# A change to a kernel

A Trainium2 kernel in raw Bass. Each change is traced through the code before it is run; then its result is given, and at the end why.

## The inputs

The reference program's inputs, by name, type and shape:

~~~text
x: float32 [3125, 128]
src: int32 [103125]
dst: int32 [103125]
L0_gnn_Wl1: float32 [128, 128]
L0_gnn_bl1: float32 [128]
L0_gnn_Wr1: float32 [128, 128]
L0_gnn_Wl2: float32 [128, 128]
L0_gnn_bl2: float32 [128]
L0_gnn_Wr2: float32 [128, 128]
L1_gnn_W_self: float32 [128, 128]
L1_gnn_b_self: float32 [128]
L1_gnn_W_neigh: float32 [128, 128]
L1_gnn_b_neigh: float32 [128]
L2_gnn_W_neigh1: float32 [128, 128]
L2_gnn_W_self1: float32 [128, 128]
L2_gnn_b_self1: float32 [128]
L2_gnn_W_neigh2: float32 [128, 128]
L2_gnn_W_self2: float32 [128, 128]
L2_gnn_b_self2: float32 [128]
L2_gnn_W_neigh3: float32 [128, 128]
L2_gnn_W_self3: float32 [128, 128]
L2_gnn_b_self3: float32 [128]
L3_gnn_Wq: float32 [128, 128]
L3_gnn_bq: float32 [128]
L3_gnn_Wk: float32 [128, 128]
L3_gnn_bk: float32 [128]
L3_gnn_Wv: float32 [128, 128]
L3_gnn_bv: float32 [128]
L3_gnn_Wo: float32 [128, 128]
L3_gnn_bo: float32 [128]
L3_gnn_gamma1: float32 [128]
L3_gnn_beta1: float32 [128]
L3_gnn_gamma2: float32 [128]
L3_gnn_beta2: float32 [128]
~~~

## The kernel

This version passes the check below. Parts that the changes do not touch are left out, as marked.

~~~python
from contextlib import ExitStack
import concourse.bass as bass
from concourse import mybir
F32 = mybir.dt.float32
BF16 = mybir.dt.bfloat16
I32 = mybir.dt.int32
ALU = mybir.AluOpType
ACT = mybir.ActivationFunctionType
AX = mybir.AxisListType
ENG = mybir.EngineType
P = 128
N = 3125
E = 103125
D = 128
H = 8
DH = D // H
NT = -(-N // P)
NP = NT * P
NA = 3136
# ... lines 20 to 25 left out
GC = 4
GS = 6
GE = GC * GS * P
DT = 7
# ... lines 30 to 36 stand in the diff
LOWEST = 0.006737946999085467
QW = 42
QE = 8 * P
QN = GE // QE
# ... lines 41 to 46 left out
PEELED = 5
# ... lines 48 to 51 left out
PARTS = 3
YW = PARTS * D
# ... lines 54 to 56 left out
S_IN = (1, 2, 3, 4, 5, 6)
# ... lines 58 to 68 left out
class Num:
    def __init__(self, c, k=None, m=2):
        self.c, self.k, self.m = c, k, m
    def __add__(self, n):
        return Num(self.c + n, self.k, self.m)
    def __sub__(self, n):
        return self + -n
    def value(self, scale=1):
        return self.c * scale if self.k is None else self.k * (self.m * scale) + self.c * scale
    def slot(self, n=2):
        return self.c % n
    def count(self, engine, sem, held=None):
        if self.c > 0:
            engine.wait_ge(sem, self.value())
            if held is not None:
                engine.sem_inc(held, 1)
    def landed(self, engine, sems, held=None):
        if self.c >= 0:
            n = len(sems)
            turn = (self.c // n + 1) * 16
            engine.wait_ge(sems[self.slot(n)], turn if self.k is None else self.k * (self.m // n * 16) + turn)
            if held is not None:
                engine.sem_inc(held, 1)
class Chain:
    def __init__(self, engine, sem):
        self.engine, self.sem, self.steps, self.turned = engine, sem, 0, 0
# ... lines 95 to 102 left out
    def step(self, ins):
        self.start(ins)
        self.settle()
# ... lines 106 to 113 left out
def over_tiles(chain, step, lag, peeled=PEELED):
    for dt in range(peeled):
        before = chain.steps
# ... lines 117 to 123 left out
def over_tiles_ending(chain, step, lag, peeled=PEELED):
    for dt in range(peeled):
        before = chain.steps
# ... lines 127 to 133 left out
def peeled(p):
    return PEELED_LAST if p == 6 else PEELED
def exists(dt, lag):
    assert lag < PEELED
# ... lines 138 to 141 left out
def nth(passes, p, dt):
    return dt + NT * passes.index(p)
# ... lines 144 to 146 left out
def program(nc, t):
    with ExitStack() as ctx:
# ... lines 149 to 152 left out
        v.s = [dram(f"self_term{i}", (NP, D)) for i in range(2)]
        v.x = [dram(f"residual{i}", (NP, D)) for i in range(3)]
        v.h = dram("attention_input", (NP, D))
        v.kv = dram("keys_values", (NP, 2 * D))
        v.query_parts = dram("query_parts", (NP, YW), BF16)
        v.kt = dram("key_parts_turned", (NT * PARTS * P, P), BF16)
        v.qt = dram("query_parts_turned", (PARTS * P, DN), BF16)
        v.dense_counts = dram("dense_counts", (NP, DN), BF16)
        v.rel_rows = dram("group_rel_rows", (NC * P,), BF16)
        v.rel_cols = dram("group_rel_cols", (P, NC))
        v.ident = ctx.enter_context(nc.sbuf_tensor("ident", [P, P], F32))
        v.y_table = dram("y_table", (NP, YW), BF16)
        v.q_table = dram("q_table", (NP, D))
        v.totals = dram("totals", (NP, TW))
        v.odd = ctx.enter_context(nc.sbuf_tensor("odd_edges", [1, 1], I32))
        v.bases = ctx.enter_context(nc.sbuf_tensor("group_bases", [1, LEAD + NG + 4], I32))
        v.first_index = ctx.enter_context(nc.sbuf_tensor("first_index", [P, (GS - 1) * GC], I32))
# ... lines 170 to 176 stand in the diff
        with nc.If(odd < 1):
            dense_layers(nc, t, v, counts)
            attention(nc, t, v, counts)
        with nc.Else():
            dense_layers(nc, t, v, counts, by_edge=True)
            attention_by_edge(nc, t, v, counts)
class Room:
    def __init__(self, whole, start=0):
        self.whole, self.at = whole, start
    def take(self, name, shape, dt=F32):
        size = 1
        for n in shape[1:]:
            size *= n
        units = size * (1 if dt == BF16 else 2)
        piece = self.whole[0:shape[0], self.at:self.at + units]
        self.at += units + -units % 16
        assert self.at <= NT * NA + D, name
        piece = piece if dt == BF16 else piece.bitcast(dt)
        names = "abcd"[:len(shape) - 1]
        return piece.rearrange(f"p ({' '.join(names)}) -> p {' '.join(names)}", **dict(zip(names[1:], shape[2:])))
def phase(nc, stack, tag="", clear=False):
    handles = []
    def sb(name, shape, dt=F32):
        return stack.enter_context(nc.sbuf_tensor(name + tag, shape, dt))
    def ps(name, n):
        return [stack.enter_context(nc.psum_tensor(f"{name}{i}{tag}", [P, 512], F32)) for i in range(n)]
    def sem(name):
        if not clear:
            return stack.enter_context(nc.semaphore(name + tag))
        handles.append(nc.alloc_semaphore(name + tag))
        return handles[-1]
# ... lines 208 to 213 left out
def build_counts(nc, t, v, counts):
# ... lines 215 to 217 left out
    with ExitStack() as ctx:
        sb, ps, sem = phase(nc, ctx, "_build", clear=True)
# ... lines 220 to 246 left out
        words, ends = counts[:, :].bitcast(F32), (0, 3584, 10752, 30208, (NT * NA + D) // 2)
# ... lines 248 to 263 left out
        cols = counts[:, 0:NT * NA].rearrange("p (t n) -> p t n", n=NA)
# ... lines 265 to 275 left out
        held = sem("held")
        block = ctx.enter_context(nc.Block())
# ... lines 278 to 302 left out
        def _(pool):
# ... lines 304 to 334 left out
            def differences(g):
# ... lines 336 to 338 left out
                nc.gpsimd.tensor_tensor(square[:, g.slot(), :, :].rearrange("p (h c) n -> p h c n", h=2)[:, :, 0:BY_POOL, :],
                                        place.unsqueeze(1).unsqueeze(1).to_broadcast([P, 2, BY_POOL, P]),
                                        lows.unsqueeze(3).to_broadcast([P, 2, BY_POOL, P]), ALU.subtract).then_inc(diff_ready, 1)
# ... lines 342 to 350 left out
        def _(dve):
# ... lines 352 to 355 left out
            nc.vector.scalar_tensor_tensor(start_i[:, :], start_f[:, :], float(NA - WP), start_f[:, :], ALU.min, ALU.min).then_inc(start_ready, 1)
# ... lines 357 to 360 left out
            nc.vector.tensor_tensor(col_rel[:, :], dst_cols[:, :], col_base[:, :], ALU.subtract).then_inc(rel_ready, 1)
# ... lines 362 to 366 left out
            nc.vector.tensor_tensor(row_rel[:, :, :], dst_rows[:, :, :], row_base[:, :].unsqueeze(2).to_broadcast([P, CR, P]),
                                    ALU.subtract).then_inc(rel_ready, 1)
            chain.step(nc.vector.tensor_tensor(gap[:, :], v.bases[:, LEAD + 1:LEAD + NG + 1], v.bases[:, LEAD:LEAD + NG], ALU.subtract))
# ... lines 370 to 372 left out
            chain.step(nc.vector.tensor_scalar(gap_flag[:, 2:3], base_row[:, LEAD + NG + 4:LEAD + NG + 5], float(DN), None, ALU.is_ge))
# ... lines 374 to 383 left out
            for n in range(2):
                chain.step(nc.vector.tensor_tensor(pairs[0][:, :, n:n + 1], pairs[1][:, :, n:n + 1], pairs[2][:, :, 0:1], ALU.subtract))
# ... lines 386 to 411 left out
            def turn(k, last=False, flag=False):
                for j in range(UB // GB):
# ... lines 414 to 418 left out
                    _, first = nc.values_load_multi_w_load_instructions(
                        pair_starts[:, :, bass.ds(k * (UB // 2) + j * (GB // 2), GB // 2), 0], engines=(ENG.DVE,), min_val=0,
                        max_val=NA - WP, skip_runtime_bounds_check_because="bounded above by the min, below by the node numbers")
                    for i in range(GB):
# ... lines 423 to 425 left out
                        window = cols[:, :, bass.ds(first[i % 2 * (GB // 2) + i // 2], WP)]
# ... lines 427 to 464 left out
            def step(g):
                two_squares(g + 1)
                one_hot(g)
                other_squares(g + 1)
# ... lines 469 to 500 left out
def dense_layers(nc, t, v, counts, by_edge=False):
    RING = 4
    with ExitStack() as ctx:
        sb, ps, sem = phase(nc, ctx, "_by_edge" if by_edge else "", clear=by_edge)
        def sems(name, n=2):
            return [sem(f"{name}{i}") for i in range(n)]
# ... lines 507 to 515 left out
        kT = y3[0][:, 11:13, 0:2 * D].bitcast(F32)
        kT_part = y3[0][:, 13:15, 0:YW].rearrange("p a (k n) -> p a k n", k=PARTS)
        kT_rest = y3[0][:, 15, 0:2 * D].bitcast(F32)
# ... lines 519 to 540 left out
        w_in, w_q = sems("w_in"), sem("wq_in")
        s_ld, s_st, q_st, h_st = (sems(n) for n in ("s_ld", "s_st", "q_st", "h_st"))
        x_ld, x_st = (sems(n, RING) for n in ("x_ld", "x_st"))
        consts = sem("pass_consts")
        z_ready, z_read, out_ready, ss_ready, power_ready = (
            sem(n) for n in ("z_ready", "z_read", "out_ready", "ss_ready", "power_ready"))
# ... lines 547 to 549 left out
        h_ready, t_done, hT_ready, d_done, ys_ready, y_ready, s_ready = (
            sem(n) for n in ("h_ready", "t_done", "hT_ready", "d_done", "ys_ready", "y_ready", "s_ready"))
        bias_summed, part_ready, qkv_ready = sem("bias_summed"), sem("part_ready"), sem("qkv_ready")
# ... lines 553 to 559 stand in the diff
        dve_steps, act_steps, pool_steps, sp_steps = (sem(n) for n in ("p_dve", "p_act", "p_pool", "p_sp"))
        held = sem("held")
        WEIGHTS = [("L0_gnn_Wl1", "L0_gnn_Wr1"), ("L0_gnn_Wl2", "L0_gnn_Wr2"), ("L1_gnn_W_neigh", "L1_gnn_W_self"),
                   ("L2_gnn_W_neigh1", "L2_gnn_W_self1"), ("L2_gnn_W_neigh2", "L2_gnn_W_self2"),
                   ("L2_gnn_W_neigh3", "L2_gnn_W_self3"), ("L3_gnn_Wk", "L3_gnn_Wv")]
        BIASES = [("L0_gnn_bl1",), ("L0_gnn_bl2",), ("L1_gnn_b_self", "L1_gnn_b_neigh"), ("L2_gnn_b_self1",),
                  ("L2_gnn_b_self2",), ("L2_gnn_b_self3",), ("L3_gnn_bk", "L3_gnn_bv")]
        loads = [16 * (2 + len(b)) for b in BIASES]
# ... lines 568 to 573 stand in the diff
        def sync_passes(sp, passes):
            def load_weights(p):
                for n, name in enumerate(WEIGHTS[p]):
# ... lines 577 to 579 left out
            def load(p, dt):
                n = nth(ALL, p, dt)
                if p:
                    k = nth(S_IN, p, dt)
                    (k - 1).count(sp, out_ready, held)
                    nth(ALL, p - 1, dt).landed(sp, s_st, held)
                    sp.dma_start(s_in[:, k.slot(), :], rows(v.s[(p - 1) % 2], dt)).then_inc(s_ld[k.slot()], 16)
                if p in X_IN:
                    (n - (RING - 1)).count(sp, h_ready, held)
                    if p:
                        (nth(X_OUT, p, dt) - RING).landed(sp, x_st, held)
                    if p > 2:
                        nth(X_OUT, {3: 2, 6: 3}[p], dt).landed(sp, x_st, held)
                    k = nth(X_IN, p, dt)
                    sp.dma_start(x_in[:, k.slot(RING), :], rows(X_SRC[p], dt)).then_inc(x_ld[k.slot(RING)], 16)
                if p and by_edge:
                    k = nth(S_IN, p, dt)
                    (k - 1).count(sp, z_ready, held)
                    sp.dma_start(z_in[:, k.slot(), 0:D], rows(v.totals, dt)[:, 0:D]).then_inc(z_ld[k.slot()], 16)
                    sp.dma_start(z_in[:, k.slot(), YW:YW + H], rows(v.totals, dt)[:, D:TW]).then_inc(z_ld[k.slot()], 16)
            def load_next(p, dt):
                if dt.k is None and dt.c >= NT - 1:
                    if dt.c == NT - 1 and p < 6 and not by_edge:
# ... lines 603 to 605 left out
            def store_x(p, dt):
                if p in X_OUT:
                    k = nth(X_OUT, p, dt)
                    (k + 1).count(sp, x_ready, held)
                    sp.dma_start(rows(v.x[X_OUT.index(p)], dt), x_in[:, nth(X_IN, p, dt).slot(RING), :]).then_inc(x_st[k.slot(RING)], 16)
# ... lines 611 to 615 left out
            def store(p, dt):
# ... lines 617 to 620 left out
                else:
                    (dt + 1).count(sp, qkv_ready, held)
                    sp.dma_start(rows(v.kv, dt), qkv[:, dt.slot(), 0:2 * D]).then_inc(s_st[n.slot()], 16)
                    if by_edge:
                        sp.dma_start(rows(v.q_table, dt), qkv[:, dt.slot(), 2 * D:3 * D]).then_inc(q_st[dt.slot()], 16)
            def store_queries(p, dt):
                n = nth(ALL, p, dt)
                if p == 6 and not by_edge:
                    (n + 1).count(sp, y_ready, held)
                    sp.dma_start(rows(v.query_parts, dt), q_part[:, dt.slot(), :]).then_inc(q_st[dt.slot()], 16)
            def store_keys(p, dt):
                if p == 6 and not by_edge:
                    (dt + 1).count(sp, kT_split, held)
                    sp.dma_start(v.kt[bass.ds(dt.value(PARTS * P), PARTS * P), :].rearrange("(k p) n -> p k n", p=P),
                                 kT_part[:, dt.slot(), :, :]).then_inc(kT_st[dt.slot()], 16)
                    if dt.k is None and dt.c < DT:
# ... lines 637 to 648 stand in the diff
                sp.wait_ge(z_zeroed, passes[0] + 1)
            if 0 in passes:
# ... lines 651 to 655 left out
            for p in passes:
                if p == 6:
                    sp.wait_ge(z_ready, NT * 5)
                    sp.dma_start(wq, t["L3_gnn_Wq"]).then_inc(w_q, 16)
                    sp.dma_start(bq, t["L3_gnn_bq"].partition_broadcast(P)).then_inc(w_q, 16)
                    if not by_edge:
# ... lines 662 to 665 left out
                if p == 4 and not by_edge:
                    sp.dma_start(v.dense_counts.rearrange("(t p) n -> p t n", p=P),
                                 counts[:, 0:NT * NA].rearrange("p (t n) -> p t n", n=NA)[:, :, 0:DN]).then_inc(dense_st, 16)
                if p == passes[0] and p:
                    load(p, Num(0))
                def step(dt):
                    first = dt.k is None and dt.c == 0
                    if not (p == 0 and dt.k is None and dt.c < 2):
                        load_next(p, dt)
                    if p and first:
                        sp.wait_ge(d_done, NT * p)
                        sp.wait_ge(s_ready, NT * p)
                        if p < 6:
                            load_weights(p + 1)
                    stage(lambda d: store_x(p, d), dt, LAG[p][0] + 1)
                    stage(lambda d: store_h(p, d), dt, LAG[p][1] + 1)
# ... lines 682 to 689 stand in the diff
            for sem_, n in ((s_st, nth(ALL, 6, Num(NT - 1))), (x_st, nth(X_OUT, 6, Num(NT - 1))), (h_st, Num(NT - 1)),
                            (q_st, Num(NT - 1))):
                for back in range(len(sem_)):
# ... lines 693 to 701 stand in the diff
            if 0 in passes:
                chain.step(nc.gpsimd.memset(y3[0][:, :, YW:YW + 2], 1.0))
# ... lines 704 to 707 left out
            if by_edge:
# ... lines 709 to 733 left out
            def self_term(p, dt):
# ... lines 735 to 737 left out
                (n + 1).count(pool, ys_ready)
                (n - 2).landed(pool, s_st)
# ... lines 740 to 746 stand in the diff
                    pool.sem_inc(held, 1)
                    chain.step(nc.gpsimd.tensor_scalar(parts[:, 1, :], kT_rest, 1.0, None, ALU.mult))
                    nc.gpsimd.tensor_tensor(parts[:, 2, :], kT_rest, parts[:, 1, :], ALU.subtract).then_inc(kT_split, 1)
                    (dt + 1).count(pool, kT_split)
                    if dt.k is None and dt.c < DT:
                        (dt + 1).count(pool, qT_part_ready)
                        parts = qT_part[:, dt.slot(), :, :]
                        nc.gpsimd.tensor_tensor(kT_rest, qT[:, dt.slot(), :], parts[:, 0, :], ALU.subtract).then_inc(qT_rest, 1)
                        pool.wait_ge(qT_rest, 2 * dt.c + 1)
                        nc.gpsimd.tensor_scalar(parts[:, 1, :], kT_rest, 1.0, None, ALU.mult).then_inc(qT_rest, 1)
                        pool.wait_ge(qT_rest, 2 * dt.c + 2)
                        nc.gpsimd.tensor_tensor(parts[:, 2, :], kT_rest, parts[:, 1, :], ALU.subtract).then_inc(qT_split, 1)
                        (dt + 1).count(pool, qT_split)
            for p in passes:
                if p:
                    weights_landed(pool, p)
                if p == 6 and not by_edge:
# ... lines 764 to 768 left out
                def step(dt):
                    new_x, norm, _, last = LAG[p]
                    if p < 6:
                        stage(lambda d: self_term(p, d), dt, last + 1)
                    stage(lambda d: h_norm(p, d), dt, norm)
                    stage(lambda d: deviation(p, d), dt, new_x)
                    stage(lambda d: sum_norm(p, d), dt, 0)
                    stage(lambda d: split_turned(p, d), dt, PEELED - 2)
                over_tiles(chain, step, PEELED - 2 if p == 6 else LAG[p][3] + 1, peeled(p))
        def tensor_passes(pe, passes):
            chain = pe_chain
            pe.wait_ge(consts, 1)
            def transpose(p, dt):
# ... lines 782 to 784 left out
                if p == 6 and not by_edge and dt.k is None and 2 <= dt.c < DT + 2:
                    (dt - 1).count(pe, qT_read)
                nc.tensor.transpose(t_bank[n.slot()][:, 0:P], h[:, n.slot(), :], v.ident[:, :]).then_inc(t_done, 1)
            def products(p, dt):
# ... lines 789 to 800 left out
                if p == 6:
                    ins = nc.tensor.matmul(out_[:, 2 * D:3 * D], hT[:, n.slot(), :], wq, start=True, stop=True)
                    if not by_edge:
# ... lines 804 to 807 left out
                        if dt.k is None and dt.c < DT:
# ... lines 809 to 811 left out
            def bank(p, dt):
                return z_bank[nth(S_IN, p, dt).slot(AHEAD)]
            def product(p, dt, source):
                width = YW + 1 if p == 1 else YW
                return nc.tensor.matmul(bank(p, dt)[:, 0:width], counts[:, bass.ds(dt.value(P) + source * NA, P)],
                                        y3[(p - 1) % 2][:, source, 0:width], start=source == 0, stop=source == NT - 1)
            def source_for_first_tiles(d):
                (d + 1).count(pe, y_ready)
                for n in range(AHEAD):
                    nc.tensor.matmul(z_bank[n][:, 0:YW + 1], counts[:, bass.ds(d.value(NA) + n * P, P)],
# ... lines 822 to 825 left out
            def begin(p, number):
                for i in range(begun_products[p], min(begun_products[p] + number, AHEAD * EARLY)):
                    source, n = (i, 0) if i < EARLY else divmod(i - EARLY, AHEAD - 1)
                    n += i >= EARLY
                    if source == 0:
                        (nth(S_IN, p, Num(n)) - (AHEAD - 1)).count(pe, z_read)
# ... lines 832 to 836 left out
            def finish_first_pass(first):
                for source in range(first, NT):
                    pe.wait_ge(y_ready, source + 1)
                    for n in range(AHEAD):
                        ins = product(1, Num(n), source)
                        if source == NT - 1:
                            ins.then_inc(z_ready, 1)
            def neighbour_sum(p, dt):
                k = nth(S_IN, p, dt)
                begun = dt.k is None and dt.c < AHEAD
                if by_edge:
# ... lines 848 to 851 left out
                    nc.tensor.matmul(bank(p, dt)[:, 0:width], v.ident[:, :], z_in[:, k.slot(), 0:width],
                                     start=True, stop=True).then_inc(z_ready, 1)
# ... lines 854 to 859 left out
                first = begun_sources[p][dt.c] if begun else 0
                if first == 0:
                    (k - (AHEAD - 1)).count(pe, z_read)
                for source in range(first, NT):
# ... lines 864 to 866 left out
                    if source == NT - 1:
                        ins.then_inc(z_ready, 1)
# ... lines 869 to 875 left out
                    if source == max(first, LATE_TURN if begun else 0, TURN_AT[p][0]):
                        stage(lambda d: transpose(p, d), dt, TURNED[p])
                    if source == (NT - 1 if begun else max(first + 4, TURN_AT[p][1])):
                        stage(lambda d: products(p, d), dt, TURNED[p])
            for p in passes:
                weights_landed(pe, p)
                def step(dt):
                    if p and (dt.k is not None or dt.c < NT):
                        neighbour_sum(p, dt)
                        return
                    filling = dt.k is None and NT <= dt.c and 0 < p < 6 and not by_edge
                    if filling and dt.c == NT:
                        begin(p + 1, FILL[p][0])
                    stage(lambda d: transpose(p, d), dt, TURNED[p])
                    if filling:
                        begin(p + 1, FILL[p][1])
                    stage(lambda d: products(p, d), dt, TURNED[p])
                    if filling:
                        begin(p + 1, FILL[p][2])
                    if p == 0 and not by_edge:
                        stage(source_for_first_tiles, dt, PEELED - 1)
                if p == 1 and not by_edge:
                    finish_first_pass(NT + TURNED[0] - PEELED + 1)
                over_tiles(chain, step, TURNED[p], peeled(p))
        def scalar_passes(act, passes):
            chain = act_chain
            act.wait_ge(consts, 1)
            if 0 in passes and not by_edge:
# ... lines 904 to 920 left out
            def query_part(p, dt):
                if p == 6:
                    (dt + 1).count(act, qkv_ready)
                    if by_edge:
                        nth(ALL, p, dt - 1).count(act, y_ready)
                    else:
                        (dt - 2).landed(act, q_st)
                    nc.scalar.activation(q_part[:, dt.slot(), 0:D], qkv[:, dt.slot(), 2 * D:3 * D], ACT.Copy,
                                         scale=float(DH) ** -0.5).then_inc(part_ready, 1)
            def turned_parts(p, dt):
                if p == 6 and not by_edge:
# ... lines 932 to 935 left out
                    (dt - 1).count(act, kT_split)
                    (dt - 2).landed(act, kT_st)
                    nc.scalar.activation(kT[:, dt.slot(), :], d_bank[n.slot()][:, 3 * D:4 * D], ACT.Identity,
                                         bias=bk_col).then_inc(kT_read, 1)
                    turn_query = dt.k is None and dt.c < DT
                    if turn_query:
                        (dt - 1).count(act, qT_split)
                        (dt - 2).landed(act, qT_st)
# ... lines 944 to 946 left out
                    nc.scalar.activation(kT_part[:, dt.slot(), 0, :], kT[:, dt.slot(), :], ACT.Copy).then_inc(kT_part_ready, 1)
# ... lines 948 to 950 left out
            def sum_squares(p, dt):
                n = nth(ALL, p, dt)
                if p in NORMED:
                    k = nth(S_IN, p, dt)
# ... lines 955 to 962 left out
            def next_h(p, dt):
                n = nth(ALL, p, dt)
                (n - 1).count(act, t_done)
                if p == 6:
                    (dt - 2).landed(act, h_st)
# ... lines 968 to 973 left out
                if p in (4, 5):
                    (nth(S_IN, p, dt) + 1).count(act, out_ready)
# ... lines 976 to 1001 left out
                def step(dt):
                    new_x, norm, log, last = LAG[p]
                    if p in (0, 1, 6):
                        stage(lambda d: turned(p, d), dt, TURNED[p])
                    stage(lambda d: log_map(p, d), dt, log)
                    if norm:
                        stage(lambda d: next_h(p, d), dt, norm)
                    stage(lambda d: tanh(p, d), dt, new_x)
                    if p not in (0, 1, 6):
                        stage(lambda d: turned(p, d), dt, TURNED[p])
                    stage(lambda d: second(p, d), dt, last)
                    stage(lambda d: sum_squares(p, d), dt, 0)
                    stage(lambda d: logs(p, d), dt, norm)
                    if p == 6:
                        stage(lambda d: query_part(p, d), dt, last + 2)
                        stage(lambda d: turned_parts(p, d), dt, last + 2)
                    if not norm:
                        stage(lambda d: next_h(p, d), dt, norm)
                over_tiles(chain, step, LAG[p][3] + 2 * (p == 6), peeled(p))
        def vector_passes(dve, passes):
# ... lines 1022 to 1024 left out
            def new_out(p, dt):
                n = nth(ALL, p, dt)
                this = out[:, n.slot(), :]
                if p:
                    k = nth(S_IN, p, dt)
                    z = z_bank[k.slot(AHEAD)]
                    k.count(dve, out_ready)
                    (k + 1).count(dve, z_ready)
# ... lines 1033 to 1039 left out
                    k.landed(dve, s_ld)
# ... lines 1041 to 1044 left out
            def new_x(p, dt):
# ... lines 1046 to 1051 left out
                if p:
# ... lines 1053 to 1060 left out
                    if p == 6:
                        (nth(S_IN, p, dt) + 1).count(dve, out_ready)
                    k.landed(dve, x_ld)
# ... lines 1064 to 1068 left out
                else:
                    k.landed(dve, x_ld)
# ... lines 1071 to 1086 left out
            def log_factor(p, dt):
                n = nth(ALL, p, dt)
                if p == 2:
                    (nth(SCALED, p, dt) + 1).count(dve, fn_ready)
                    chain.step(nc.vector.tensor_tensor(col(n, LOG1), col(n, LOG1), col(n, LOG2), ALU.subtract))
                    nc.vector.tensor_scalar(col(n, FAC), col(n, LOG1), 0.5, col(n, RMAX), ALU.mult, ALU.mult).then_inc(fac_ready, 1)
            def second(p, dt):
                n = nth(ALL, p, dt)
                nth(ALL, p, dt).count(dve, y_ready)
                if p < 6:
                    part = [y3[p % 2][:, bass.ds(dt.value(), 1), i * D:i * D + D].rearrange("p a d -> p (a d)") for i in range(PARTS)]
                    (n + 1).count(dve, ys_ready)
                    chain.step(nc.vector.tensor_tensor(rest[:, :], ys[:, n.slot(), 0:D], part[0], ALU.subtract))
                else:
                    part = [q_part[:, dt.slot(), i * D:i * D + D] for i in range(PARTS)]
                    (dt + 1).count(dve, part_ready)
                    chain.step(nc.vector.scalar_tensor_tensor(rest[:, :], qkv[:, dt.slot(), 2 * D:3 * D], float(DH) ** -0.5, part[0],
                                                              ALU.mult, ALU.subtract))
                chain.step(nc.vector.tensor_copy(part[1], rest[:, :]))
                nc.vector.tensor_tensor(part[2], rest[:, :], part[1], ALU.subtract).then_inc(y_ready, 1)
            def biased(p, dt):
                n = nth(ALL, p, dt)
                (n + 1).count(dve, d_done)
                (n - 2).landed(dve, s_st)
                if by_edge:
                    (dt - 2).landed(dve, q_st)
                chain.step(nc.vector.tensor_tensor(qkv[:, dt.slot(), 0:2 * D], d_bank[n.slot()][:, 0:2 * D], bias[p % 2][:, :], ALU.add))
                nc.vector.tensor_tensor(qkv[:, dt.slot(), 2 * D:3 * D], d_bank[n.slot()][:, 2 * D:3 * D], bq, ALU.add).then_inc(qkv_ready, 1)
            def input_step(dt):
                last = LAG[0][3] + 1
                if exists(dt, 0):
                    dt.landed(dve, x_ld)
                    seen = chain.start(nc.vector.bn_stats(stat[:, dt.slot(RING), BN], x_in[:, dt.slot(RING), :]))
                if exists(dt, last):
                    split = dt - last
                    parts = [y3[0][:, bass.ds(split.value(), 1), i * D:i * D + D].rearrange("p a d -> p (a d)") for i in range(PARTS)]
                    split.count(dve, y_ready)
                    (split + 1).count(dve, ys_ready)
                    left = chain.start(nc.vector.tensor_tensor(rest[:, :], ys[:, split.slot(), 0:D], parts[0], ALU.subtract))
# ... lines 1126 to 1129 left out
                if exists(dt, last):
                    chain.wait(left)
                    second_part = chain.start(nc.vector.tensor_copy(parts[1], rest[:, :]))
                stage(lambda d: norm_bias(0, d), dt, LAG[0][1])
# ... lines 1134 to 1139 stand in the diff
                    dve.wait_ge(w_q, 32)
                def step(dt):
                    if p == 0:
                        input_step(dt)
                        return
                    x, norm, log, last = LAG[p]
                    stage(lambda d: log_factor(p, d), dt, log)
                    if norm > x:
                        stage(lambda d: norm_bias(p, d), dt, norm)
                    if x:
                        stage(lambda d: new_x(p, d), dt, x)
                    stage(lambda d: new_out(p, d), dt, 0)
                    stage(lambda d: log_argument(p, d), dt, norm)
                    if not x:
                        stage(lambda d: new_x(p, d), dt, x)
# ... lines 1155 to 1160 stand in the diff
                block.sync(lambda sp: sync_passes(sp, passes))
                block.gpsimd(lambda pool: pool_passes(pool, passes))
# ... lines 1163 to 1165 left out
        if not by_edge:
            run(ALL)
            return
        for p in ALL:
            if p:
                sum_by_edge(nc, t, v, counts, z_bank[0], y3[(p - 1) % 2], f"_{p}")
            run((p,))
def attention(nc, t, v, counts):
    RG = GS
# ... lines 1175 to 1185 left out
    WIDE_TILES, SIDE = GC, DN - GC * P
    LAST_AT = GS * NG + 1
    BATCHES = ((0, 4), (4, DT))
    GATHER_PART, SUMS_AT = PARTS * DH, GS * (NT + 1) - 4
    PR = 8
    WIDE = GC * P
    BN, MV, LOG, RSTD = slice(0, 6), slice(6, 8), 8, 9
# ... lines 1193 to 1199 stand in the diff
        node_of_edge = room.take("spread", [P, 2, GE], BF16)
        pick = room.take("pick", [P, MR, GC, P])
# ... lines 1202 to 1210 left out
        key_stack = holes[0].take("key_stack", [P, 2, H, P], BF16)
        query_stack = v.query_stack
# ... lines 1213 to 1215 left out
        tile_counts = room.take("tile_counts", [P, 2, DN], BF16)
        weighted = [holes[1 + n // 2].take("weighted", [P, WIDE]) for n in range(PR)]
        room_below = holes[6].take("room_below", [P, 2, WIDE])
# ... lines 1219 to 1225 stand in the diff
        key_rows = v.kt.rearrange("(r h) n -> r (h n)", h=H)
        src_cols = sb("a_src", [P, NC], I32)
        rel_cols = sb("a_rel", [P, NC])
        index = sb("a_index", [P, RG, GC], I32)
# ... lines 1230 to 1235 left out
        stat, tile_stat = sb("a_stat", [P, 2, 12]), sb("a_tile_stat", [P, DT, 12])
# ... lines 1237 to 1264 left out
        held = sem("a_held")
# ... lines 1266 to 1270 left out
        block = ctx.enter_context(nc.Block())
# ... lines 1272 to 1304 left out
        def over_steps(step, chain=None, per_turn=0):
# ... lines 1306 to 1318 left out
        def _(sp):
            sp.dma_start(first_wide[:, :], t["group_first"][0:LEAD + NG + 4].partition_broadcast(P)).then_inc(first_ld, 16)
            def bases(pair, k=None):
# ... lines 1322 to 1325 left out
                first = pair * 2 * QN + QN if k is None else k * (2 * QN) + (pair * 2 * QN + QN)
                _, query_regs = nc.values_load_multi_w_load_instructions(
                    v.query_bases[0:1, bass.ds(first, 2 * QN)], engines=(ENG.SP,), min_val=0, max_val=QLAST,
# ... lines 1329 to 1343 left out
            def load_tile(g):
# ... lines 1345 to 1348 left out
                for first in range(0, P, GATHER_PART):
                    last = min(first + GATHER_PART, P)
                    sp.dma_start(key_stack[first:last, n, :, :].rearrange("p h n -> p (h n)"),
                                 rows_now[0:last - first, :]).then_inc(tile_ld[n], 16)
# ... lines 1353 to 1380 left out
            load_wide(Num(0))
            _, first_bases = nc.values_load_multi_w_load_instructions(
                v.query_bases[0:1, 0:QN], engines=(ENG.SP,), min_val=0, max_val=QLAST,
# ... lines 1384 to 1389 stand in the diff
            turn(Num(0), regs, 0)
            sp.dma_start(wo[:, :], t["L3_gnn_Wo"]).then_inc(w_ld, 16)
# ... lines 1392 to 1421 left out
        def _(pool):
            def step(s, g, j):
                if sub(s):
                    (s - (RG - 2)).count(pool, index_ready, held)
                    (s - (RG - 1)).count(pool, msg_done, held)
                    (s - (LEAD_OF_GATHERS - 1)).count(pool, prod_done, held)
                    preloaded = s.k is None and s.c < RG - 1
                    for c in range(GC):
                        column = v.first_index[:, s.c * GC + c:s.c * GC + c + 1] if preloaded else index[:, j, c:c + 1]
                        nc.gpsimd.indirect_dma_start(rows_kv[:, j, c, :], None, v.kv,
                                                     bass.IndirectOffsetOnAxis(column, 0)).then_inc(gathered[j], 16)
                    if s.k is None and s.c == 0:
                        nc.gpsimd.iota(iota[:, :].bitcast(I32), [[1, P]], base=0, channel_multiplier=0).then_inc(iota_ready, 1)
                        pool.wait_ge(iota_ready, 1)
                        nc.gpsimd.tensor_copy(iota[:, :], iota[:, :].bitcast(I32)).then_inc(iota_ready, 1)
# ... lines 1437 to 1441 left out
        def _(act):
            chain = Chain(act, act_steps)
            nc.scalar.preload_act_table_set("natural_log_exp_and_others")
            def stage_index(s, j):
                nc.scalar.activation(index[:, j, :], src_cols[:, bass.ds((s + SKIP).value(GC), GC)], ACT.Copy).then_inc(index_ready, 1)
            act.wait_ge(consts, 6)
            def square(s, g, j):
                if j == 0:
                    g.landed(act, wide_ld)
# ... lines 1451 to 1480 left out
            def step(s, g, j):
# ... lines 1482 to 1511 left out
                if s.k is None and s.c == SUMS_AT + 1:
                    act.wait_ge(sums_turned, 1)
                    for i in range(DT):
# ... lines 1515 to 1517 left out
                        alone = tile_bank(DT)[:, i * HC:i * HC + HC]
# ... lines 1519 to 1559 left out
        def _(pe):
# ... lines 1561 to 1573 left out
            def value(g, h):
# ... lines 1575 to 1589 left out
                elif h % H == ALONE:
                    for n in range(nodes(h) // P):
                        ins = nc.tensor.matmul(value_bank[1][:, SIDE:WIDE], placed(ALONE, h // H * WIDE_TILES + n),
                                               weighted[u.slot(PR)][:, n * P:n * P + P], start=False, stop=last and n == DT - WIDE_TILES - 1 and h > H)
# ... lines 1594 to 1889 left out
def add_by_edge(nc, t, v, sb, stack, tag, bank, table=None):
    attend = table is None
    _, _, sem = phase(nc, stack, f"_ge{tag}", clear=True)
# ... lines 1893 to 1899 left out
    index = sb("index", [P, 2], I32)
# ... lines 1901 to 1903 left out
    same, before = sb("same", [P, P], dt), sb("before", [P, P])
    dup, count = sb("dup", [P, 1]), sb("count", [P, 1])
# ... lines 1906 to 1909 left out
    cols_in, consts, low_ready, zeroed, tables_ready, landed, row_in, staged = (sem(n) for n in ("cols_in", "consts", "low_ready", "zeroed", "tables_ready", "landed", "row_in", "staged"))
    got, clip_ready, exp_ready, msg_ready = (sem(n) for n in ("got", "clip", "exp", "msg"))
    summed, new_ready, dve_steps, pool_steps, held = (sem(n) for n in ("summed", "new", "dve", "pool", "held"))
# ... lines 1913 to 1917 left out
    def chunk_before(engine, k):
        if not isinstance(k, int):
            engine.wait_ge(landed, k * 16)
    with nc.Block() as block:
        @block.sync
        def _(sp):
# ... lines 1924 to 1936 left out
            sp.wait_ge(landed, NCE * 16)
        @block.gpsimd
        def _(pool):
# ... lines 1940 to 1946 left out
            def chunk(k):
                pool.wait_ge(staged, k + 1)
                pool.sem_inc(held, 1)
                nc.gpsimd.indirect_dma_start(rows_in[:, :], None, v.kv if attend else v.y_table,
                                             bass.IndirectOffsetOnAxis(index[:, 0:1], 0)).then_inc(got, 16)
                nc.gpsimd.indirect_dma_start(old[:, :], None, v.totals, bass.IndirectOffsetOnAxis(index[:, 1:2], 0)).then_inc(got, 16)
                if attend:
                    nc.gpsimd.indirect_dma_start(q_rows[:, :], None, v.q_table,
                                                 bass.IndirectOffsetOnAxis(index[:, 1:2], 0)).then_inc(got, 16)
                pool.wait_ge(new_ready, k + 1)
                pool.sem_inc(held, 1)
                nc.gpsimd.indirect_dma_start(v.totals, bass.IndirectOffsetOnAxis(target[:, :], 0), new[:, :], None,
                                             bounds_check=NP - 1, oob_is_err=False).then_inc(landed, 16)
            over_chunks(pool, chunk)
        @block.scalar
        def _(act):
            act.wait_ge(cols_in, 32)
            act.wait_ge(low_ready, 1)
            def chunk(k):
                chunk_before(act, k)
                nc.scalar.activation(index[:, 0:1], src_cols[:, bass.ds(k, 1)], ACT.Copy).then_inc(held, 1)
                nc.scalar.activation(index[:, 1:2], low_cols[:, bass.ds(k, 1)], ACT.Copy).then_inc(staged, 1)
# ... lines 1969 to 2063 left out
def finish(nc, t, v, sums, tag=""):
    with ExitStack() as ctx:
        sb, ps, sem = phase(nc, ctx, tag)
        RING = 4
        FIRST, SECOND, LAST = 1, 2, 4
        def sems(name):
            return [sem(f"{name}{i}") for i in range(RING)]
# ... lines 2071 to 2087 left out
        h_ld, x_ld, st = sems("f_h_ld"), sems("f_x_ld"), sems("f_st")
# ... lines 2089 to 2093 left out
        held = sem("f_held")
# ... lines 2095 to 2109 left out
            def step(dt):
                stage(load_h, dt, 0)
                stage(load_x, dt, 1)
                stage(store, dt, LAST)
# ... lines 2114 to 2142 left out
            def step(dt):
                stage(deviation(0), dt, FIRST)
                stage(scale, dt, SECOND + 1)
                stage(result, dt, LAST)
                stage(deviation(1), dt, SECOND)
# ... lines 2148 to 2166 left out
            def step(dt):
                stage(transpose_values, dt, 0)
                stage(transpose_normed, dt, SECOND + 1)
                stage(product, dt, SECOND + 1)
# ... lines 2171 to 2181 left out
            def step(dt):
                stage(relu, dt, LAST)
                stage(copy, dt, SECOND + 1)
            over_tiles(Chain(act, act_steps), step, LAST)
        @block.vector
        def _(dve):
            chain = Chain(dve, dve_steps)
            dve.wait_ge(w_in, 16 * 6)
            def step(dt):
                values, first, second, third, last = (dt - lag for lag in range(5))
# ... lines 2192 to 2290 left out
~~~

## The check

Each version is built for the chip and then run in the instruction-level simulator with its race detector on. The run must end, and the outputs must be finite and agree with the reference within bounds. A version can fail by a data race, a semaphore race, a deadlock, NaN or inf, wrong values, a read of memory that it has not written, or a refusal by the build. The simulator fills memory that was never written with NaN and refuses most reads of bytes that still belong to an earlier tile. The race detector takes semaphore waits and drains, with what follows from them, as order. Queue order serves between TensorE's matmuls and transposes, except in the row-tile case below; on another engine it does not order a compute instruction's write after an earlier compute instruction's read, whatever the distance. It also counts as data races, when nothing orders them, two engines on one PSUM bank and 32-partition quadrant, reads included; two matmuls from different row tiles of one tiling mode into one bank and quadrant; and two Pool instructions in which different Q7 cores both read or both write the same 16 partitions, the cores being counted from each operand's start partition. A wait on an engine's compute instruction covers its earlier compute instructions. Most reads of SBUF or PSUM bytes last written under another tensor's name are refused, padding included.

## Change 1, to the kernel above

~~~diff
--- before.py
+++ after.py
@@ -30,7 +30,7 @@
 DN = DT * P
 SKIP = 56
 E0 = SKIP * GC * P
-STACK_AT = NT - H
+STACK_AT, SPILL = NT - H, NP - NA
 NG = -(-(E - E0) // GE)
 NS = -(-E // (GC * P)) - SKIP
 LASTBASE = N - P
@@ -170,7 +170,8 @@
         v.lane = ctx.enter_context(nc.sbuf_tensor("lane_f", [P, 1], F32))
         v.query_bases = ctx.enter_context(nc.sbuf_tensor("query_bases", [1, QN * (NG + 3)], I32))
         counts = ctx.enter_context(nc.sbuf_tensor("counts", [P, NT * NA + D], BF16))
-        v.query_stack = counts[:, STACK_AT * NA:NT * NA].rearrange("p (h n) -> p h n", n=NA)[:, :, 0:DN]
+        v.query_stack = counts[:, STACK_AT * NA + SPILL:NT * NA + SPILL].rearrange("p (h n) -> p h n", n=NA)[:, :, 0:DN]
+        v.kT_st = [ctx.enter_context(nc.semaphore(f"keys_turned_st{i}")) for i in range(2)]
         build_counts(nc, t, v, counts)
         odd = nc.values_load(v.odd[0:1, 0:1], min_val=0, max_val=1,
                              skip_runtime_bounds_check_because="a maximum of comparisons")
@@ -553,7 +554,8 @@
         w_turned, bq_ready, dense_st = sem("w_turned"), sem("bq_scaled"), sem("dense_counts_st")
         kT_read, kT_part_ready, kT_split, qT_read, qT_part_ready, qT_split = (
             sem(n) for n in ("kT_read", "kT_part", "kT_split", "qT_read", "qT_part", "qT_split"))
-        kT_st, qT_st, qT_rest, stack_ld = sems("kT_st"), sems("qT_st"), sem("qT_rest"), sem("stack_ld")
+        kT_st = v.kT_st
+        qT_st, qT_rest, stack_ld = sems("qT_st"), sem("qT_rest"), sem("stack_ld")
         query_rows_turned = v.qt.rearrange("(r h) n -> r h n", h=H)
         z_ld, z_zeroed = (sems("z_ld"), sem("z_zeroed")) if by_edge else (None, None)
         z_in = counts[:, 0:4 * (YW + H)].bitcast(F32).rearrange("p (a n) -> p a n", a=2)
@@ -568,6 +570,7 @@
         def weights_landed(engine, p):
             engine.wait_ge(w_in[p % 2], sum(loads[p % 2:p + 1:2]))
         X_SRC = {0: t["x"], 2: t["x"], 3: v.x[0], 6: v.x[1]}
+        SPLIT_BY_DVE = 3
         sp_chain, pool_chain, pe_chain, act_chain, dve_chain = (
             Chain(e, m) for e, m in ((nc.sync, sp_steps), (nc.gpsimd, pool_steps), (nc.tensor, sp_steps),
                                      (nc.scalar, act_steps), (nc.vector, dve_steps)))
@@ -637,12 +640,14 @@
                         (dt + 1).count(sp, qT_split, held)
                         sp.dma_start(v.qt[:, dt.c * P:dt.c * P + P].rearrange("(k p) n -> p k n", p=P),
                                      qT_part[:, dt.slot(), :, :]).then_inc(qT_st[dt.slot()], 16)
-            def load_stack():
-                sp.wait_ge(dense_st, 16)
-                (nth(S_IN, 6, Num(DT - 1)) + 1).count(sp, z_ready)
-                for d in range(DT - 2, DT):
-                    Num(d).landed(sp, qT_st)
-                for b in range(H):
+            STACK_STEPS = (DT + PEELED - 2, DT + PEELED - 1, DT + PEELED, NT - 2)
+            def load_stack(first):
+                if first == 0:
+                    sp.wait_ge(dense_st, 16)
+                    (nth(S_IN, 6, Num(DT)) + 1).count(sp, z_ready)
+                    for d in range(DT - 2, DT):
+                        Num(d).landed(sp, qT_st)
+                for b in range(first, first + 2):
                     part = b // PARTS
                     sp.dma_start(v.query_stack[b * DH:b * DH + DH, :, :], query_rows_turned[part * DH:part * DH + DH, :, :]).then_inc(stack_ld, 16)
             if by_edge:
@@ -682,8 +687,8 @@
                     stage(lambda d: store(p, d), dt, min(LAG[p][3] + 2, PEELED - 1))
                     stage(lambda d: store_queries(p, d), dt, PEELED - 1)
                     stage(lambda d: store_keys(p, d), dt, PEELED - 1)
-                    if p == 6 and not by_edge and dt.k is None and dt.c == DT + PEELED:
-                        load_stack()
+                    if p == 6 and not by_edge and dt.k is None and dt.c in STACK_STEPS:
+                        load_stack(2 * STACK_STEPS.index(dt.c))
                 over_tiles_ending(sp_chain, step, PEELED - 1 if p == 6 else min(LAG[p][3] + 2, PEELED - 1), peeled(p))
             if 6 not in passes:
                 return
@@ -693,9 +698,6 @@
                     (n - back).landed(sp, sem_, held)
             if by_edge:
                 return
-            for sem_, n in ((kT_st, Num(NT - 1)), (qT_st, Num(DT - 1))):
-                for back in range(len(sem_)):
-                    (n - back).landed(sp, sem_, held)
             sp.wait_ge(stack_ld, 16 * H)
         def pool_passes(pool, passes):
             chain = pool_chain
@@ -740,7 +742,7 @@
                 nc.gpsimd.tensor_tensor(s_out[:, n.slot(), 0:D], ys[:, n.slot(), D:2 * D], bias[p % 2][:, 0:D],
                                         ALU.add).then_inc(s_ready, 1)
             def split_turned(p, dt):
-                if p == 6 and not by_edge:
+                if p == 6 and not by_edge and (dt.k is not None or dt.c < NT - SPLIT_BY_DVE):
                     (dt + 1).count(pool, kT_part_ready)
                     parts = kT_part[:, dt.slot(), :, :]
                     chain.step(nc.gpsimd.tensor_tensor(kT_rest, kT[:, dt.slot(), :], parts[:, 0, :], ALU.subtract))
@@ -1134,6 +1136,14 @@
                 if exists(dt, last):
                     chain.wait(second_part)
                     nc.vector.tensor_tensor(parts[2], rest[:, :], parts[1], ALU.subtract).then_inc(y_ready, 1)
+            def split_turned(d):
+                dve.wait_ge(kT_split, d)
+                dve.wait_ge(kT_part_ready, d + 1)
+                parts = kT_part[:, d % 2, :, :]
+                chain.step(nc.vector.tensor_tensor(kT_rest, kT[:, d % 2, :], parts[:, 0, :], ALU.subtract))
+                chain.step(nc.vector.tensor_copy(parts[:, 1, :], kT_rest))
+                nc.vector.tensor_tensor(parts[:, 2, :], kT_rest, parts[:, 1, :], ALU.subtract).then_inc(kT_split, 1)
+                dve.wait_ge(kT_split, d + 1)
             for p in passes:
                 if p == 6:
                     weights_landed(dve, p)
@@ -1155,6 +1165,8 @@
                     stage(lambda d: second(p, d), dt, last + 1 + 2 * (p == 6))
                     if p == 6:
                         stage(lambda d: biased(p, d), dt, last + 1)
+                    if p == 6 and not by_edge and dt.k is None and dt.c - 4 >= NT - SPLIT_BY_DVE:
+                        split_turned(dt.c - 4)
                 over_tiles(chain, step, LAG[p][3] + 1 + 2 * (p == 6), peeled(p))
         def run(passes):
             with nc.Block() as block:
@@ -1193,7 +1205,7 @@
     TILES_AT = SUMS_AT + 2
     with ExitStack() as ctx:
         room = Room(counts)
-        holes = [Room(counts, (STACK_AT + n) * NA + DN) for n in range(H)]
+        holes = [Room(counts, (STACK_AT + n) * NA + SPILL + DN) for n in range(H)]
         sb, ps, sem = phase(nc, ctx)
         rows_kv = room.take("rows_kv", [P, RG, GC, 2 * D])
         rel_wide = room.take("rel_wide", [P, 2, GE], BF16)
@@ -1219,7 +1231,7 @@
         head_sums = [holes[5].take("head_sums", [P, WIDE]) for n in range(2)]
         tile_total = room.take("tile_total", [P, DT, TW])
         n2T_all = room.take("n2T_all", [P, 4, D])
-        late_holes = [Room(counts, (STACK_AT + n) * NA + DN) for n in (0, 6, 1, 2)]
+        late_holes = [Room(counts, (STACK_AT + n) * NA + SPILL + DN) for n in (0, 6, 1, 2)]
         h_all, x_all, h1_all, h2_all = ([all_tiles[:, a:b, :] for a, b in BATCHES]
                                         for all_tiles in [hole.take("tiles", [P, DT, D]) for hole in late_holes])
         assert room.at <= STACK_AT * NA
@@ -1384,6 +1396,8 @@
                 skip_runtime_bounds_check_because="bounded above by the min, below by the node numbers")
             load_queries(Num(0), first_bases)
             sp.dma_start(rel_cols[:, SKIP * GC:NC], v.rel_cols[:, SKIP * GC:NC]).then_inc(cols_ld, 16)
+            for back in range(2):
+                Num(NT - 1 - back).landed(sp, v.kT_st)
             load_tile(Num(0))
             sp.dma_start(src_cols[:, SKIP * GC:NC], t["src_cols"][:, SKIP * GC:NC]).then_inc(src_ld, 16)
             regs = bases(0)
~~~

### Trace

1. The hunks in order:
- Constants: `SPILL = NP - NA` = 3200 - 3136 = 64.
- `program`: `v.query_stack` moves 64 columns up in `counts`, and `v.kT_st` becomes two semaphores of the outer context.
- `dense_layers`: `kT_st` is an alias; `SPLIT_BY_DVE = 3`.
- SP: `load_stack(first)` runs in four parts at steps (10, 11, 12, 23), with a z_ready wait for tile 7 instead of 6.
- SP tail: the final waits on `kT_st` and `qT_st` go.
- Pool: `split_turned` skips unrolled tiles from 22 on.
- DVE: a new `split_turned(d)` is called when `dt.c - 4 >= 22`.
- `attention`: `holes` and `late_holes` move by 64; SP waits for `v.kT_st` before `load_tile(Num(0))`.

2. Bounds of the moved stack. `counts` has 25*3136 + 128 = 78528 columns. The slice is 17*3136 + 64 = 53376 to 78464, which fits and divides into 8 rows of 3136. Row h uses columns 64 to 960 of source 17+h. The last row ends at 75328 + 896 = 76224. This closes.

3. Do the stack loads overwrite counts that matmuls still need? `product` reads `dt*128 + source*NA`, 128 wide. Tile 7 reads 896 to 1024 and so overlaps 896 to 960. Tile 8 starts at 1024. Tile 24 reads 3072 to 3200, thus columns 0 to 63 of the next source, which the shifted stack leaves alone. `(nth(S_IN, 6, Num(DT)) + 1).count(sp, z_ready)` waits through tile 7, and a wait on PE covers its earlier instructions. The other reader, the `dense_counts` store, is closed by `sp.wait_ge(dense_st, 16)`. Parts two to four follow these waits on the same issuing engine.

4. Does the first part have its source in DRAM? At SP step 10, `stage(lambda d: store_keys(p, d), dt, PEELED - 1)` has just handled d = 6, the last query tile. `Num(5).landed` asks slot 1 for 48 (tiles 1, 3, 5); `Num(6).landed` asks slot 0 for 64 (tiles 0, 2, 4, 6). Both are the full totals, so every `qT_st` store has landed and the removed final `qT_st` waits lose nothing. The z_ready wait for tile 7 at SP step 10 asks for a tile loaded earlier, so it does not wait on SP's later work.

5. Are all eight loads issued? The parts start at 0, 2, 4, 6, two bands each, giving stack_ld 128 = 16*H. Steps 10 and 11 precede the old unrolled step 12. Is step 23 unrolled in `over_tiles_ending`? Its loop lines are left out. `load_next` tests `dt.k is None and dt.c == NT - 1`, so an unrolled ending exists. `landed` divides `self.m` by 4 for RING semaphores, so a useful turn holds a multiple of four tiles. An ending that keeps one such turn out of the loop leaves tiles 21 to 24 unrolled, 23 included. The printed lines favour this but do not prove it.

6. Holes. A hole runs from column 960 of its source to column 64 of the next: 2240 units. `key_stack` needs 2*8*128 = 2048. Two `weighted` tensors need 2*1024 = 2048, and two `head_sums` the same. `room_below` needs 2048, and late tiles 7*128*2 = 1792. Starts are multiples of 16 units. None meets the next stack row, and hole 6 ends below hole 7. `assert room.at <= STACK_AT * NA` still keeps the lower room below the stack.

7. Who splits tiles 22 to 24? Pool uses lag 3, so steps 25, 26, 27 give these tiles; they are tail steps past NT, so their numbers should be plain. DVE handles them at steps 26, 27, 28. Does DVE reach 28? Its lag is `LAG[p][3] + 3`, and `exists` asserts a lag below 5, so `LAG[6][3]` is at most 1. The value is left out; Pool's split at lag 3 directly behind ACT's `last + 2`, and `store_queries` at lag 4 behind DVE's `last + 3`, both fit 1. Then DVE's tail is 25 to 28 and every tile is split once.

8. Data order of the DVE split. For d = 22, `dve.wait_ge(kT_split, d)` waits for 22, which includes Pool's tile 21 and its use of shared `kT_rest`. `dve.wait_ge(kT_part_ready, d + 1)` orders ACT's writes of `kT` and part 0. ACT waited `(dt - 2).landed(act, kT_st)` before these, so the old store no longer reads the slot. The two chain steps order the writes of `kT_rest` and part 1 before their reads. The final `dve.wait_ge(kT_split, d + 1)` closes reuse of `kT_rest`. Increments 23 to 25 come only from DVE, after Pool's 22, so no wait is met by alternative increments. Operands are SBUF tensors starting at partition 0, fp32 and bf16, legal for VectorE.

9. Is there a cycle in the tail? ACT `turned_parts(24)` at step 27 needs kT_split 23, made at DVE step 26. Before that DVE does `second(22)`, needing part_ready 23 from ACT step 25, and `biased(24)`, needing the kv store of tile 22 at SP step 25. SP step 25 needs kT_split 22 for `store_keys(21)`, which Pool makes. SP step 26 stores tile 22 after DVE step 26. Steps 27 and 28 shift by one in the same way. The printed waits form no cycle.

10. Key stores over the phase boundary. In DRAM, `load_tile(Num(0))` is the first reader of `v.kt`. The new loop waits slot 0 for (24//2+1)*16 = 208, thirteen even tiles, and slot 1 for 12*16 = 192, twelve odd tiles. These are exact totals. The semaphores outlive `dense_layers`, so neither is reassigned while its DMA is in flight.

11. Can attention overwrite the SBUF source? The store of tile 24 reads `kT_part`, `y3[0][:, 13:15, 0:YW]`, 768 bytes per slot, and may still be reading when the dense Block ends. The Trainium skill's page on DMA says only the full completion increment shows that data has landed, so an engine barrier alone would not order these reads. Attention's `sb` tensors may reuse the bytes, and `first_wide` and `rel_cols` are written before SP's new wait. Other engines do not take that wait directly. The `y3` allocation and many attention allocations are left out, so an overlap with an early write cannot be formed. Writers depending on `tile_ld` are ordered. This remains a real but narrow risk, at most one slot.

12. Weighing. Stack ranges, hole sizes, semaphore totals and the split hand-over close. The riskiest access is the key store outliving its phase: its DRAM side closes at `Num(NT - 1 - back).landed(sp, v.kT_st)`, while its SBUF side rests on unseen placement and would be a data race. A hang would need step 23 to stay in a loop or a shorter DVE tail, against the printed hints. No printed line forces a failure, so a pass is the more likely result.

Verdict before the run: it passes the check (chance of passing: 64 in 100).

### Result

The version passed the check.

## Why change 1 passed

A near version failed with a data race:

~~~text
RaceCondition: Single-core race (core 0)
WRITE(counts) without proper synchronization with prior op READ(counts) which is PE instruction #4958, but this WRITE is only synchronized with PE instructions through #4937. The current op is SDMA packets on HWDGE queue of SP (qSPDynamicHW) engines 0,1,2,3,4,5,6,7,8,9,10,11,12,13,14,15 (#616 on engine 0).
Prior Instruction I-10140 :  PE Matmult out=[dt.float32@z_bank1_set:[[512, 128], [1, 384]]] in=[dt.bfloat16@y_parts1_set+6144:[[9600, 128], [1, 384]], dt.bfloat16@counts_set:R[PE_tmp_10138][[78528, 128], [1, 128]]] start_tensor_calc=False stop_tensor_calc=False tile_size=(128, 128) tile_position=(0, 0) 
[cut]
~~~

From that version to this one:

~~~diff
--- before.py
+++ after.py
@@ -31,5 +31,5 @@
 SKIP = 56
 E0 = SKIP * GC * P
-STACK_AT = NT - H
+STACK_AT, SPILL = NT - H, NP - NA
 NG = -(-(E - E0) // GE)
 NS = -(-E // (GC * P)) - SKIP
@@ -171,5 +171,5 @@
         v.query_bases = ctx.enter_context(nc.sbuf_tensor("query_bases", [1, QN * (NG + 3)], I32))
         counts = ctx.enter_context(nc.sbuf_tensor("counts", [P, NT * NA + D], BF16))
-        v.query_stack = counts[:, STACK_AT * NA:NT * NA].rearrange("p (h n) -> p h n", n=NA)[:, :, 0:DN]
+        v.query_stack = counts[:, STACK_AT * NA + SPILL:NT * NA + SPILL].rearrange("p (h n) -> p h n", n=NA)[:, :, 0:DN]
         v.kT_st = [ctx.enter_context(nc.semaphore(f"keys_turned_st{i}")) for i in range(2)]
         build_counts(nc, t, v, counts)
@@ -645,5 +645,5 @@
                 if first == 0:
                     sp.wait_ge(dense_st, 16)
-                    (nth(S_IN, 6, Num(DT - 1)) + 1).count(sp, z_ready)
+                    (nth(S_IN, 6, Num(DT)) + 1).count(sp, z_ready)
                     for d in range(DT - 2, DT):
                         Num(d).landed(sp, qT_st)
@@ -1206,5 +1206,5 @@
     with ExitStack() as ctx:
         room = Room(counts)
-        holes = [Room(counts, (STACK_AT + n) * NA + DN) for n in range(H)]
+        holes = [Room(counts, (STACK_AT + n) * NA + SPILL + DN) for n in range(H)]
         sb, ps, sem = phase(nc, ctx)
         rows_kv = room.take("rows_kv", [P, RG, GC, 2 * D])
@@ -1232,5 +1232,5 @@
         tile_total = room.take("tile_total", [P, DT, TW])
         n2T_all = room.take("n2T_all", [P, 4, D])
-        late_holes = [Room(counts, (STACK_AT + n) * NA + DN) for n in (0, 6, 1, 2)]
+        late_holes = [Room(counts, (STACK_AT + n) * NA + SPILL + DN) for n in (0, 6, 1, 2)]
         h_all, x_all, h1_all, h2_all = ([all_tiles[:, a:b, :] for a, b in BATCHES]
                                         for all_tiles in [hole.take("tiles", [P, DT, D]) for hole in late_holes])
~~~

The change could most easily have broken where the last node tile overhangs its source. `NP` is 3200 and `NA` is 3136, so tile 24 reads columns 3072 to 3200 of each source: 64 columns belong to the next one. For source 16 the matmul reads 53248 to 53376 of `counts`.

In the near version the stack began at `STACK_AT * NA` = 53312. The message's read has offset 6144 = 16 * 384, so source 16, in `y_parts1`, the operand of pass 6. Only tile 24 of that source reaches 53312. The write is an SP DMA ordered only through #4937, 21 PE instructions before #4958. That fits a late band, likely the one at step `NT - 2`, while PE was on the last tile.

`STACK_AT * NA + SPILL` starts the stack at 53376, exactly where that read ends. The shift also takes columns 896 to 960, which tile 7 reads, and `(nth(S_IN, 6, Num(DT)) + 1).count(sp, z_ready)` covers that tile.

The deciding rule is the message's: a write needs synchronisation with a prior read. The earlier kernel had the same overlap but issued all bands at step 12. What ordered them with tile 24 stands in no printed line; likely later DMAs and their waits.

The trace in hindsight. The forecast was right. Step 3 decided it: tile 24's overhang is left alone by the shifted stack, and the wait for tile 7 covers columns 896 to 960. Recounting the stack bounds, hole sizes and semaphore totals (48, 64, 208, 192, 128) gave the same values. Steps 5 and 7 rested on left-out loop lines and an unseen `LAG`; the pass settles that all bands load and each tile is split. Step 11's doubt about `kT_part` outliving its phase rested on unseen placement; in the simulator no race arose, while the chip is not run. The trace did not set the old start, 53312, against tile 24's read ending at 53376, which is the near version's fault.

To carry over. When DMA writes into a live matmul operand are spread to later steps, compute the last tile's overhang past its row (`NP - NA` here) as well as the tiles the wait names. After moving the destination, recount which tile the wait must cover.
